# A change to a kernel

A Trainium2 kernel in raw Bass. Each change is traced through the code before it is run; then its result is given, and at the end why.

## The inputs

From the reference program:

~~~python
kernel_name = 'mk_flamingo_gated_d2_seqx_r8_74a391'
~~~

The reference program's inputs, by name, type and shape:

~~~text
x: float32 [8, 128, 128]
ctx_1024: float32 [8, 120, 128]
g_xattn: float32 [2]
g_ffn: float32 [2]
L0_xattn_ln_gamma: float32 [128]
L0_xattn_ln_beta: float32 [128]
L0_xattn_w_q: float32 [128, 1024]
L0_xattn_w_kv: float32 [128, 2048]
L0_xattn_w_out: float32 [1024, 128]
L0_xattn_b_out: float32 [128]
L0_xattn_gate: float32 [1]
L0_ffn_gate_w: float32 [128, 8]
L0_ffn_gate_b: float32 [8]
L0_ffn_w1: float32 [8, 128, 256]
L0_ffn_b1: float32 [8, 256]
L0_ffn_w2: float32 [8, 256, 128]
L0_ffn_b2: float32 [8, 128]
L1_xattn_Wq: float32 [128, 128]
L1_xattn_bq: float32 [128]
L1_xattn_Wk: float32 [128, 128]
L1_xattn_bk: float32 [128]
L1_xattn_Wv: float32 [128, 128]
L1_xattn_bv: float32 [128]
L1_ffn_Wr1: float32 [128, 32]
L1_ffn_br1: float32 [32]
L1_ffn_Wr2: float32 [32, 8]
L1_ffn_br2: float32 [8]
L1_ffn_Ws1: float32 [128, 512]
L1_ffn_bs1: float32 [512]
L1_ffn_Ws2: float32 [512, 128]
L1_ffn_bs2: float32 [128]
L1_ffn_We1: float32 [8, 128, 512]
L1_ffn_be1: float32 [8, 512]
L1_ffn_We2: float32 [8, 512, 128]
L1_ffn_be2: float32 [8, 128]
~~~

## The kernel

This version passes the check below. Parts that the changes do not touch are left out, as marked.

~~~python
import concourse.bass as bass
from concourse import mybir
from contextlib import ExitStack
F32 = mybir.dt.float32
F32R = mybir.dt.float32r
BF16 = mybir.dt.bfloat16
I32 = mybir.dt.int32
U32 = mybir.dt.uint32
ALU = mybir.AluOpType
ACT = mybir.ActivationFunctionType
AX = mybir.AxisListType.X
BANKS = 8
EPS = 1e-5
def flamingo_kernel(nc: bass.Bass, t, out: bass.AP):
    B, TOK, C = t["x"].shape
    SK = t["ctx_1024"].shape[1]
    INNER = t["L0_xattn_w_q"].shape[1]
    DH = 64
    H = INNER // DH
    CH = INNER // 128
    N = B * TOK
    HALF = N // 2
    HB = B // 2
    KHALF = HB * SK
    SCALE0 = float(DH) ** -0.5
    SCALE1 = float(C) ** -0.5
    E = t["L0_ffn_w1"].shape[0]
# ... lines 28 to 32 left out
    HG = 4
    GROUPS = H // HG
    STEPS = B * GROUPS
    TILES = 2 * HALF // 128 + E - 1
    TG = 4
    TGROUPS = -(-TILES // TG)
    SLOTS = TILES * 128
    PAGES = HALF // 128
    RING = 3
    CW = C + 2
    FREE = 1 + 2 * HALF
    def group_tiles(g):
        return range(TG * g, min(TG * (g + 1), TILES))
    LT, LPV, LY = 3, 4, 7
    X0, X0N = "x", "x normed"
    schedule = []
    def expert_units(p):
        return [(1, p, e) for e in range(E)]
    def route_items(n, p):
        return [("logits", n, p), ("top", n, p), ("hot", n, p), ("weights", n, p), ("wT", n, p), ("b2", n, p)]
    def tile_items(lag=2):
        for j in range(TILES + lag):
            if j < TILES:
                if j % TG == TG - 2 and j // TG + 1 < TGROUPS:
                    schedule.append(("gT", j // TG + 1))
                schedule.append(("upt", j))
            if j >= lag:
                schedule.append(("dnt", j - lag))
    def norm_items(n, p):
        return [("stats", n, p), ("xhat", n, p), ("xT", n, p)]
    AHEAD = 7
# ... lines 64 to 70 left out
        def some():
            if rest:
                schedule.extend(rest.pop(0))
# ... lines 74 to 81 left out
    def parts_of(unit):
        return [("part", *unit, i) for i in range(HB)]
    def add_second_units(mine, between, last, into_last):
        rest = list(between)
        summed = []
        def some():
            if rest:
                schedule.extend(rest.pop(0))
        for unit in mine:
            schedule.extend(("up", *unit, c) for c in range(0, HC1 // 2))
            if last is not None and last[0] == 1:
                schedule.append(("down", *last))
                last = None
            schedule.extend(summed)
            some()
            schedule.extend(("up", *unit, c) for c in range(HC1 // 2, HC1))
            some()
            if last is not None:
                schedule.extend(parts_of(last)[0:HB // 2])
                some()
# ... lines 102 to 111 left out
    def one_by_one(items):
        return [[item] for item in items]
# ... lines 114 to 145 left out
    def with_gaps(items, after):
        return [part for item in items for part in ([[item], []] if item[0] in after else [[item]])]
    attend1 = {p: with_gaps(norm_items(2, p) + [("q1", p), ("s1", p), ("s1exp", p), ("pT1", p), ("o1", p)], ("xhat",))
               for p in range(2)}
# ... lines 150 to 155 left out
    chain = [[]] + attend1[0] + into_ff1
    chain = [(rest[k] if k < len(rest) else []) + items for k, items in enumerate(chain)]
    chain = [splits[k:k + 1] + items for k, items in enumerate(chain)]
    chain[0] = [("consts",)] + chain[0]
# ... lines 160 to 172 left out
    tile_items()
    add_second_units(behind_tiles, [], None, [])
    schedule.insert(-1, ("comb",))
    def by_scalar(item):
        return item[0] == "v0" or item[2] == 1 or (item[0] == "q0" and item[1] % 2 == 1)
    def part_key(item):
        _, n, p, e, i = item
        return ("down2" if (n, p, e) == units[-1] and i >= HB // 2 else "down", n, p, e)
    fill_at = {}
    fills_of_bank = [0] * BANKS
    def plan(key, bank):
        fill_at[key] = (bank, fills_of_bank[bank])
        fills_of_bank[bank] += 1
    FILLS = ("ctxT", "cols", "v0", "k0", "xT", "q0", "logits", "wT", "b2", "k1", "v1", "q1", "s1", "pT1", "o1",
# ... lines 187 to 190 left out
    for item in schedule:
        if item[0] in FILLS and 0 <= step < STEPS + LY - 1:
            spare = (4, 6) if item[0] == "q0" else (0, 1) if item[0] == "up" else (6,)
            plan(item, spare[turn % len(spare)])
            turn += 1
# ... lines 196 to 215 left out
    with ExitStack() as ctx:
        def sb(name, shape, dt=F32):
            return ctx.enter_context(nc.sbuf_tensor(f"{name}_sb", shape, dt))
        def sem(name):
            return ctx.enter_context(nc.semaphore(name))
        bank = [ctx.enter_context(nc.psum_tensor(f"bank{i}", [128, 512], F32)) for i in range(BANKS)]
        bank_full = [sem(f"bank_full{i}") for i in range(BANKS)]
        bank_read = [sem(f"bank_read{i}") for i in range(BANKS)]
        def ps(key):
            return bank[fill_at[key][0]]
        def full(key):
            return bank_full[fill_at[key][0]]
        def read(key):
            return bank_read[fill_at[key][0]]
        def wait_full(eng, key):
            b, n = fill_at[key]
            eng.wait_ge(bank_full[b], n + 1)
        def wait_read(eng, key):
            b, n = fill_at[key]
            eng.wait_ge(bank_read[b], n + 1)
        def open_bank(eng, key):
            b, n = fill_at[key]
            if n:
                eng.wait_ge(bank_read[b], n)
            return bank[b]
# ... lines 241 to 243 left out
        xnT_hi, xnT_lo = sb("xnT_hi", [C, N], F32R), sb("xnT_lo", [C, N], F32R)
        xhat_wide = sb("xhat", [128, B, CW])
        xhat = xhat_wide[:, :, 0:C]
        xnT = sb("xnT", [C, N])
        w_q = sb("w_q", [C, INNER])
# ... lines 249 to 260 left out
        ROW_G = ROW_BS1 + HC1
        ROWS = ROW_G + 5
# ... lines 263 to 278 left out
        mv = sb("mv", [128, B, 2])
        veps = sb("veps", [128, B])
        rstd = sb("rstd", [128, B])
        logits = sb("logits", [128, B, E])
        probs = sb("probs", [128, B, E])
        small = sb("small", [128, B])
        small2 = sb("small2", [128, B])
        psum1 = sb("psum1", [128, B])
        top = sb("top", [128, B, 8])
        top_at = sb("top_at", [128, B, 8], U32)
        top_atf = sb("top_atf", [128, B, 8])
        topw = sb("topw", [128, B, 2])
        wts = sb("wts", [128, B, E])
        wtsT = ctx_tok[0:E, :, :].rearrange("p b c -> p (b c)")
        with ExitStack() as turn1:
            def sb1(name, shape, dt=F32):
                return turn1.enter_context(nc.sbuf_tensor(f"{name}_sb", shape, dt))
            ctxT_hi, ctxT_lo = sb1("ctxT_hi", [C, B * SK], F32R), sb1("ctxT_lo", [C, B * SK], F32R)
        with ExitStack() as turn1:
            w1_hi, w1_lo = sb1("w1_hi", [C, E, HID0], F32R), sb1("w1_lo", [C, E, HID0], F32R)
        w1_after = sb("w1_after", [C, 2 * E * HID0])
        with ExitStack() as turn1:
            w_q_hi, w_q_lo = sb1("w_q_hi", [C, INNER], F32R), sb1("w_q_lo", [C, INNER], F32R)
        hot = sb("hot", [128, 2, B, E])
        hotw = sb("hotw", [128, 2, HB, E])
        pT0_all = sb("pT0", [128, 2, HG, 128])
        pT0_own = pT0_all[0:SK]
        p0_ring = sb("p0", [128, 4, HG, SK])
        negmax = sb("negmax", [128, 2, HG])
        sum0 = sb("sum0", [128, 2, HG])
        recip0 = sb("recip0", [128, 2, HG])
        p0 = [p0_ring[:, (i + 2) % 4] for i in range(4)]
        with ExitStack() as turn1:
            w_v_hi, w_v_lo = sb1("w_v_hi", [C, INNER], F32R), sb1("w_v_lo", [C, INNER], F32R)
            w_k_hi, w_k_lo = sb1("w_k_hi", [C, INNER], F32R), sb1("w_k_lo", [C, INNER], F32R)
        with ExitStack() as turn1:
            qT = sb1("qT", [128, CH, N])
            kT = sb1("kT", [128, CH, B * SK])
            v0 = sb1("v0", [SK, B, H, DH])
        we1 = sb("we1", [C, E + 1, HID1])
        we1_hi, we1_lo = sb("we1_hi", [C, E + 1, HID1], F32R), sb("we1_lo", [C, E + 1, HID1], F32R)
        be1 = sb("be1", [E, HID1])
        before_m = sb("before_m", [128, 128], BF16)
        ones_m = sb("ones_m", [128, 128], BF16)
        lower_e = sb("lower_e", [128, E, E])
        iota_j = sb("iota_j", [128, TILES])
        iota_p = sb("iota_p", [128, 1])
        filled = sb("filled", [128, PAGES])
        sel = sb("sel", [128, HB + 1, E], BF16)
        more = sb("more", [128, E, PAGES])
        tiles_of = sb("tiles_of", [128, E])
        lowers = sb("lowers", [128, E, E])
        start_of = sb("start_of", [128, E])
        slot_of = sb("slot_of", [128, HB, E])
        slot_k = sb("slot_k", [128, 2, HB, E])
        slot_f = sb("slot_f", [128, 2, HB])
        slots = sb("slots", [128, 2, HB], I32)
        targets = sb("targets", [128, TILES], I32)
        target_f = sb("target_f", [128, TILES])
        second = sb("second", [128, TILES])
        pad_f = sb("pad_f", [128, TILES])
        free_row = sb("free_row", [128, TILES])
        skipped = sb("skipped", [128, E])
        page_of = sb("page_of", [128, TILES], I32)
        page_f = sb("page_f", [128, TILES])
        past = sb("past", [128, TILES, E])
        tile_ef = sb("tile_ef", [128, TILES])
        tile_e = sb("tile_e", [128, TILES], I32)
        tile_hot = sb("tile_hot", [E, TILES])
        bias_t = sb("bias_t", [128, HC1, TILES])
        comb_w = sb("comb_w", [128, HB, 2])
        hT = sb("hT", [128, 2, HC1, HALF])
        q1T = sb("q1T", [C, N])
        k1T = sb("k1T", [C, B * SK])
        v1 = sb("v1", [SK, B, C])
        r1T = sb("r1T", [R1, N])
        p1 = p0_ring[:].rearrange("p r h k -> p (r h) k")[:, 0:B, :]
        pT1 = w_out[0:SK]
        oT = w_kv[:, :].rearrange("p (r c q) -> p r c q", r=2, q=128)
        def w1_tile(j):
            per = E * HID0 // HID1
            if j < per:
                return w1[:].rearrange("p e h -> p (e h)")[:, HID1 * j:HID1 * (j + 1)]
            if j < 2 * per:
                return w2[:].rearrange("p e k c -> p (e k c)")[:, HID1 * (j - per):HID1 * (j - per + 1)]
            return w1_after[:, HID1 * (j - 2 * per):HID1 * (j - 2 * per + 1)]
        x_rows_wide = w_kv[:, 0:TILES * CW].rearrange("p (j c) -> p j c", c=CW)
        x_rows = x_rows_wide[:, :, 0:C]
        y_of = w_q[:, :].rearrange("p (k b c) -> p k b c", k=2, c=C)
        xsT = pT0_all[:].rearrange("p r h q -> p r (h q)")
        hT_t = p0_ring[:].rearrange("p r h k -> p (r h k)")[:, 0:RING * HC1 * 128] \
            .rearrange("p (r c q) -> p r c q", r=RING, q=128)
        xs_hbm = nc.dram_tensor("xs_hbm", (E * HALF + 128, CW), F32).ap()
        ys_hbm = nc.dram_tensor("ys_hbm", (FREE + SLOTS, C), F32).ap()
        pT0_in_w_q = w_q[0:SK, :].rearrange("p (r h q) -> p r h q", r=2, q=128)
        pT0 = [pT0_own[:, 0], pT0_own[:, 1], pT0_in_w_q[:, 0], pT0_in_w_q[:, 1]]
        split_turn = {0: 0, 1: 2, 3: 4}
        parts = {
            "w_v": (w_kv[:, INNER:], w_v_hi[:], w_v_lo[:]),
            "w_k": (w_kv[:, 0:INNER], w_k_hi[:], w_k_lo[:]),
            "w_q": (w_q[:], w_q_hi[:], w_q_lo[:]),
            "w1": tuple(w[:].rearrange("p e h -> p (e h)") for w in (w1, w1_hi, w1_lo)),
            "we1": tuple(w[:].rearrange("p e h -> p (e h)") for w in (we1, we1_hi, we1_lo)),
        }
        loaded = {}
        for name in ("ctx_0", "ctx_1", "x", "w_v", "w_k", "w_q", "w_out", "cols", "w1", "w2", "we1", "we2", "wqkv1",
                     "router", "rows", "b_out", "gates", "be1", "xs_clear"):
            loaded[name] = sem(f"loaded_{name}")
        zeroed = sem("zeroed")
        ident_ready = sem("ident_ready")
        consts_ready = sem("consts_ready")
        exps0_ready = sem("exps0_ready")
        bias0_ready = sem("bias0_ready")
        recip_ready = sem("recip_ready")
        tanh_ready = sem("tanh_ready")
        dve_chain = sem("dve_chain")
        pool_chain = sem("pool_chain")
        var_ready = sem("var_ready")
        rstd_ready = sem("rstd_ready")
        xhat_ready = sem("xhat_ready")
        probs_ready = sem("probs_ready")
        probs1_ready = sem("probs1_ready")
        bias1_ready = sem("bias1_ready")
        hi_ready = sem("hi_ready")
        lo_ready_dve = sem("lo_ready_dve")
        lo_ready_pool = sem("lo_ready_pool")
        x_split = sem("x_split")
        ctx_split = sem("ctx_split")
        x_ready = sem("x_ready")
        router_in = sem("router_in")
        router_exp = sem("router_exp")
        weights_ready = sem("weights_ready")
        stored = sem("stored")
        w1_landed = [sem(f"w1_landed{j}") for j in range(TILES)]
        xs_landed = [sem(f"xs_landed{j}") for j in range(TILES)]
        scattered = sem("scattered")
        gathered = [sem(f"gathered{i}") for i in range(HB)]
        tables_ready = sem("tables_ready")
        sel_ready = sem("sel_ready")
        tile_e_ready = sem("tile_e_ready")
        tile_e_map = sem("tile_e_map")
        tile_hot_ready = sem("tile_hot_ready")
        slots_ready = sem("slots_ready")
        targets_ready = sem("targets_ready")
        returned = sem("returned")
        def split_cols(name, i):
            width = HID0 if name == "w1" else 512
            return slice(width * i, width * (i + 1))
        def half_of(p):
            if isinstance(p, tuple):
                return slice(*p)
            return slice(HB * p, HB * (p + 1))
        def bcast_rows(src, rows):
            return src.rearrange("(a n) -> a n", a=1).partition_broadcast(rows)
        block = ctx.enter_context(nc.Block())
        LOAD_COUNT = {"cols": 8, "rows": 4, "gates": 3, "router": 5, "wqkv1": 3, "we1": 2, "we2": 2}
        def wait_loaded(eng, name):
            eng.wait_ge(loaded[name], 16 * LOAD_COUNT.get(name, 1))
        row = lambda v: v.rearrange("(a n) -> a n", a=1)
        @block.sync
        def _(sp):
            def load(dst, src, name):
                sp.dma_start(dst, src).then_inc(loaded[name], 16)
            load(ctx_tok[:, 0:HB], t["ctx_1024"][0:HB].rearrange("b s c -> s b c"), "ctx_0")
            load(w_kv[:, INNER:], t["L0_xattn_w_kv"][:, INNER:], "w_v")
            load(ctx_tok[:, HB:B], t["ctx_1024"][HB:B].rearrange("b s c -> s b c"), "ctx_1")
            load(x[:], t["x"].rearrange("b s c -> s b c"), "x")
            load(w_kv[:, 0:INNER], t["L0_xattn_w_kv"][:, 0:INNER], "w_k")
            load(w_q[:], t["L0_xattn_w_q"], "w_q")
            sp.wait_ge(zeroed, 1)
            load(col_rows[ROW_B1:ROW_BE1, :], t["L0_ffn_b1"].rearrange("e (k p) -> (e k) p", p=128), "cols")
            load(col_rows[ROW_BE1:ROW_BS1, :], t["L1_ffn_be1"].rearrange("e (k p) -> (e k) p", p=128), "cols")
            load(col_rows[ROW_BS1:ROW_G, :], t["L1_ffn_bs1"].rearrange("(k p) -> k p", p=128), "cols")
            load(col_rows[GAMMA:GAMMA + 1, :], row(t["L0_xattn_ln_gamma"]), "cols")
            load(col_rows[BETA:BETA + 1, :], row(t["L0_xattn_ln_beta"]), "cols")
            load(col_rows[BQ:BQ + 1, :], row(t["L1_xattn_bq"]), "cols")
            load(col_rows[BK:BK + 1, :], row(t["L1_xattn_bk"]), "cols")
            load(col_rows[BR1:BR1 + 1, 0:R1], row(t["L1_ffn_br1"]), "cols")
            load(gates[:, 0:2], bcast_rows(t["g_xattn"], 128), "gates")
            load(gates[:, 2:4], bcast_rows(t["g_ffn"], 128), "gates")
            load(gates[:, 4:5], bcast_rows(t["L0_xattn_gate"], 128), "gates")
            load(b_out_row[:], bcast_rows(t["L0_xattn_b_out"], 128), "b_out")
            load(w_out[:], t["L0_xattn_w_out"].rearrange("(k p) c -> p k c", p=128), "w_out")
            load(w1[:], t["L0_ffn_w1"].rearrange("e c h -> c e h"), "w1")
            load(w2[:], t["L0_ffn_w2"].rearrange("e (k p) c -> p e k c", p=128), "w2")
            load(we2[:, 0:E], t["L1_ffn_We2"].rearrange("e (k p) c -> p e k c", p=128), "we2")
            load(we2[:, E], t["L1_ffn_Ws2"].rearrange("(k p) c -> p k c", p=128), "we2")
            load(xs_hbm.rearrange("(j s) c -> s j c", s=64),
                 zero_rows.unsqueeze(1).broadcast_to([64, E * HALF // 64 + 2, CW]), "xs_clear")
            wait_full(sp, ("s0", STEPS - 1))
            wait_full(sp, ("o0", STEPS - 1))
            load(we1[:, 0, :], t["L1_ffn_Ws1"], "we1")
            load(we1[:, 1:], t["L1_ffn_We1"].rearrange("e c h -> c e h"), "we1")
            load(be1[:], t["L1_ffn_be1"], "be1")
            e_regs = [ctx.enter_context(sp.register(f"w1_of_tile{j}")) for j in range(TILES)]
            page_regs = [ctx.enter_context(sp.register(f"page_of_tile{j}")) for j in range(TILES)]
            sp.wait_ge(tile_e_ready, 1)
            sp.reg_load(e_regs, tile_e[0:1, :])
            sp.reg_load(page_regs, page_of[0:1, :])
            wait_read(sp, ("down", 1, 1, E - 1))
            def load_w1(js):
                for j in js:
                    e = sp.snap(e_regs[j], min_val=0, max_val=E - 1)
                    sp.dma_start(w1_tile(j), t["L1_ffn_We1"][bass.ds(e, 1), :, :].rearrange("a c h -> (a c) h")) \
                        .then_inc(w1_landed[j], 16)
            load_w1(range(0, TG))
            sp.wait_ge(scattered, 16 * 2 * HB)
            pages = xs_hbm.rearrange("(j s) c -> j s c", s=128)
            for g in range(TGROUPS):
                for j in group_tiles(g):
                    page = sp.snap(page_regs[j], min_val=0, max_val=E * PAGES)
                    sp.dma_start(x_rows_wide[:, j, :], pages[bass.ds(page, 1), :, :].rearrange("a s c -> (a s) c")) \
                        .then_inc(xs_landed[j], 16)
                load_w1(range(TG * (g + 1), min(TG * (g + 2), TILES)))
            sp.wait_ge(returned, 16 * TILES)
            for i in range(HB):
                for k in range(2):
                    at = HALF * k + 1 + 128 * i
                    sp.dma_start(y_of[:, k, i, :], ys_hbm[at:at + 128, :]).then_inc(gathered[i], 16)
            for i, b in enumerate([*range(HB, B), *range(0, HB, 2)]):
                sp.wait_ge(x_ready, i + 1 if b >= HB else HB + b + 1)
                sp.dma_start(out[b], x[:, b, :]).then_inc(stored, 16)
            sp.wait_ge(stored, 16 * B)
        @block.gpsimd
        def _(pool):
            nc.gpsimd.memset(col_rows_all[:], 0.0).then_inc(zeroed, 1)
            nc.gpsimd.memset(ident[:], 0.0).then_inc(pool_chain, 1)
            pool.wait_ge(pool_chain, 1)
            nc.gpsimd.affine_select(out=ident[:], in_=ident[:], compare_op=ALU.not_equal, fill=1.0,
                                    base=0, pattern=[[-1, 128]], channel_multiplier=1).then_inc(ident_ready, 1)
            nc.gpsimd.memset(minus_half[:], -0.5).then_inc(consts_ready, 1)
            for e in range(E):
                nc.gpsimd.memset(iota_e[:, e:e + 1], float(e)).then_inc(consts_ready, 1)
            pool.wait_ge(consts_ready, E + 1)
            def load(dst, src, name):
                pool.dma_start(dst, src).then_inc(loaded[name], 16)
            late = [
                (bv_row[:], bcast_rows(t["L1_xattn_bv"], SK), "rows"),
                (bs2_row[:], bcast_rows(t["L1_ffn_bs2"], 128), "rows"),
                (gate_b_row[:], bcast_rows(t["L0_ffn_gate_b"], 128), "rows"),
                (br2_row[:], bcast_rows(t["L1_ffn_br2"], 128), "rows"),
                (gate_w[:], t["L0_ffn_gate_w"], "router"),
                (wr1[:], t["L1_ffn_Wr1"], "router"),
                (wr2[:], t["L1_ffn_Wr2"], "router"),
                (b2_0[:], t["L0_ffn_b2"], "router"),
                (b2_1[:], t["L1_ffn_be2"], "router"),
                (wqkv1[:, 0], t["L1_xattn_Wq"], "wqkv1"),
                (wqkv1[:, 1], t["L1_xattn_Wk"], "wqkv1"),
                (wqkv1[:, 2], t["L1_xattn_Wv"], "wqkv1"),
            ]
            norms = splits = 0
            for item in schedule:
                if item[0] == "split":
                    splits += 1
                    if item[1] != "w_v":
                        raw, hi, lo = parts[item[1]]
                        at = split_cols(*item[1:])
                        pool.wait_ge(hi_ready, splits)
                        nc.gpsimd.tensor_tensor(lo[:, at], raw[:, at], hi[:, at].bitcast(F32), ALU.subtract) \
                            .then_inc(lo_ready_pool, 1)
                    if item == ("split", "w_q", 1):
                        for load_args in late[:4]:
                            load(*load_args)
                elif item[0] == "attend" and 0 <= item[1] - 1 < STEPS:
                    j = item[1] - 1
                    pool.wait_ge(recip_ready, j + 1)
                    nc.gpsimd.tensor_tensor(p0[j % 4], p0[j % 4], recip0[:, j % 2, :].unsqueeze(2)
                                            .broadcast_to([128, HG, SK]), ALU.mult).then_inc(probs_ready, 1)
                    if 8 <= j < len(late) + 4:
                        load(*late[j - 4])
                elif item[0] == "consts":
                    wait_full(pool, ("s0", STEPS - 1))
                    wait_full(pool, ("o0", STEPS - 1))
                    nc.gpsimd.memset(ones_m[:], 1.0).then_inc(pool_chain, 1)
                    nc.gpsimd.memset(lowers[:], 1.0).then_inc(pool_chain, 1)
                    pool.wait_ge(pool_chain, 3)
                    nc.gpsimd.affine_select(out=before_m[:], in_=ones_m[:], compare_op=ALU.is_gt, fill=0.0,
                                            base=0, pattern=[[1, 128]], channel_multiplier=-1) \
                        .then_inc(tables_ready, 1)
                    nc.gpsimd.affine_select(out=lower_e[:], in_=lowers[:], compare_op=ALU.is_gt, fill=0.0,
                                            base=0, pattern=[[1, E], [-1, E]], channel_multiplier=0) \
                        .then_inc(tables_ready, 1)
                    for j in range(TILES):
                        nc.gpsimd.memset(iota_j[:, j:j + 1], float(j)).then_inc(tables_ready, 1)
                    for m in range(PAGES):
                        nc.gpsimd.memset(filled[:, m:m + 1], 128.0 * m).then_inc(tables_ready, 1)
                    nc.gpsimd.memset(sel[:, HB, :], 0.0).then_inc(tables_ready, 1)
                    for b in range(HB):
                        nc.gpsimd.iota(xhat_wide[:, HB + b, C:C + 1], [[0, 1]], base=1 + 128 * b, channel_multiplier=1,
                                       allow_small_or_imprecise_dtypes=True).then_inc(tables_ready, 1)
                    nc.gpsimd.iota(free_row[:], [[128, TILES]], base=FREE, channel_multiplier=1,
                                   allow_small_or_imprecise_dtypes=True).then_inc(tables_ready, 1)
                elif item[0] == "scatter":
                    i = item[1]
                    if i == 0:
                        pool.wait_ge(slots_ready, 1)
                        pool.wait_ge(loaded["xs_clear"], 16)
                    else:
                        pool.wait_ge(scattered, 16 * 2 * i)
                    for k in range(2):
                        pool.indirect_dma_start(
                            out=xs_hbm, out_offset=bass.IndirectOffsetOnAxis(
                                ap=slots[:, k, i:i + 1].bitcast(U32), axis=0),
                            in_=xhat_wide[:, HB + i, :], in_offset=None).then_inc(scattered, 16)
                elif item[0] == "dnt":
                    j = item[1]
                    pool.wait_ge(targets_ready, j // TG + 1)
                    wait_read(pool, item)
                    pool.indirect_dma_start(
                        out=ys_hbm, out_offset=bass.IndirectOffsetOnAxis(
                            ap=targets[:, j:j + 1].bitcast(U32), axis=0),
                        in_=x_rows[:, j, :], in_offset=None).then_inc(returned, 16)
                elif item[0] == "stats":
                    p = item[2]
                    bs = half_of(p)
                    norms += 1
                    pool.wait_ge(var_ready, norms)
                    nc.gpsimd.tensor_tensor(rstd[:, bs], veps[:, bs], minus_half[:, bs], ALU.pow) \
                        .then_inc(rstd_ready, 1)
        @block.scalar
        def _(act):
            def copy_out(key, dst, src):
                wait_full(act, key)
                nc.scalar.copy(dst, src).then_inc(read(key), 1)
            shifted = biases1 = 0
            gates_done = False
            for item in schedule:
                kind = item[0]
                if kind == "split":
                    name, i = item[1:]
                    raw, hi, lo = parts[name]
                    at = split_cols(name, i)
                    wait_loaded(act, name)
                    nc.scalar.copy(hi[:, at], raw[:, at]).then_inc(hi_ready, 1)
                elif kind == "v0":
                    _, b, p = item
                    copy_out(item, v0[:, b, H // 2 * p:H // 2 * (p + 1), 0:DH],
                             ps(item)[0:SK, :].rearrange("p (h d) -> p h d", d=DH))
                elif kind == "k0" and item[2] == 1:
                    if not gates_done:
                        gates_done = True
                        wait_loaded(act, "gates")
                        nc.scalar.activation(tanhs[:], gates[:], ACT.Tanh).then_inc(tanh_ready, 1)
                    copy_out(item, kT[:, item[1], KHALF:2 * KHALF], ps(item)[:, 0:KHALF])
                elif kind == "q0" and by_scalar(item):
                    _, c, p = item
                    wait_full(act, item)
                    nc.scalar.mul(qT[:, c, HALF * p:HALF * (p + 1)], ps(item)[:, :], SCALE0).then_inc(read(item), 1)
                elif kind == "attend":
                    i = item[1]
                    j = i - LT
                    if 0 <= j < STEPS:
                        if j >= 4:
                            wait_full(act, ("o0", (j - 4) | 1))
                        copy_out(("pT0", j), pT0[j % 4],
                                 ps(("pT0", j))[0:SK, :].rearrange("p (h q) -> p h q", h=HG))
                    j = i - LPV
                    if 0 <= j < STEPS and j % 2:
                        b, half = j // GROUPS, (j % GROUPS) // 2
                        if b >= 2:
                            wait_full(act, ("y0", b - 2))
                        copy_out(("o0", j), oT[:, b % 2, half * CH // 2:(half + 1) * CH // 2, :],
                                 ps(("o0", j))[:, :].rearrange("p (c q) -> p c q", q=128))
                    if i < STEPS and i % 2 == 0:
                        wait_read(act, ("s0", i))
                        nc.scalar.activation(p0[i % 4], p0[i % 4], ACT.Exp) \
                            .then_inc(exps0_ready, 1)
                    elif i < STEPS:
                        act.wait_ge(bias0_ready, i // 2 + 1)
                        if i >= 4:
                            wait_full(act, ("pT0", i - 4))
                        for h in range(HG):
                            last = nc.scalar.activation(p0[i % 4][:, h, :], ps(("s0", i))[:, SK * h:SK * (h + 1)],
                                                        ACT.Exp, bias=negmax[:, 1, h:h + 1])
                        last.then_inc(read(("s0", i)), 1)
                elif (kind == "logits" and item[1] == 1) or kind == "lexp":
                    bs = half_of(item[2])
                    shifted += 1
                    act.wait_ge(router_in, shifted)
                    nc.scalar.activation(probs[:, bs], logits[:, bs], ACT.Exp).then_inc(router_exp, 1)
                elif kind == "tau":
                    bs = half_of(item[1])
                    shifted += 1
                    act.wait_ge(router_in, shifted)
                    nc.scalar.activation(small[:, bs], small2[:, bs], ACT.Exp, scale=0.5).then_inc(router_exp, 1)
                elif kind == "s1exp":
                    p = item[1]
                    key = ("s1", p)
                    biases1 += 1
                    act.wait_ge(bias1_ready, biases1)
                    for i, b in enumerate(range(HB * p, HB * (p + 1))):
                        nc.scalar.activation(p1[:, b, :], ps(key)[:, SK * i:SK * (i + 1)], ACT.Exp,
                                             bias=small[:, b:b + 1], accum_out=psum1[:, b:b + 1]) \
                            .then_inc(read(key) if i == HB - 1 else probs1_ready, 1)
                elif kind == "up":
                    _, n, p, e, c = item
                    u = unit_at[(n, p, e)]
                    if u >= 2:
                        wait_full(act, ("down", *units[u - 2]))
                    wait_full(act, item)
                    if n == 1:
                        col = ROW_B1 + e * HC0 + c
                    else:
                        col = (ROW_BE1 + e * HC1 if e < E else ROW_BS1) + c
                    nc.scalar.activation(hT[:, u % 2, c, :], ps(item)[:, :], ACT.Relu if n == 1 else ACT.Silu,
                                         bias=cols[:, col:col + 1]).then_inc(read(item), 1)
                elif kind == "upt":
                    j = item[1]
                    if j >= RING:
                        wait_full(act, ("dnt", j - RING))
                    if j == 0:
                        wait_read(act, ("bias",))
                    wait_full(act, item)
                    for c in range(HC1):
                        last = nc.scalar.activation(hT_t[:, j % RING, c, :], ps(item)[:, 128 * c:128 * (c + 1)],
                                                    ACT.Silu, bias=bias_t[:, c, j:j + 1])
                    last.then_inc(read(item), 1)
            for b in range(1, HB, 2):
                act.wait_ge(x_ready, HB + b + 1)
                act.dma_start(out[b], x[:, b, :]).then_inc(stored, 16)
        @block.vector
        def _(dve):
            chain = [0]
            def link(ins):
                chain[0] += 1
                ins.then_inc(dve_chain, 1)
                dve.wait_ge(dve_chain, chain[0])
            def copy_out(key, dst, src):
                wait_full(dve, key)
                nc.vector.tensor_copy(dst, src).then_inc(read(key), 1)
            def split_two(raw, hi, lo, signal):
                link(nc.vector.tensor_copy(hi, raw))
                nc.vector.tensor_tensor(lo, raw, hi.bitcast(F32), ALU.subtract).then_inc(signal, 1)
            def attend(i):
                if i < STEPS:
                    key = ("s0", i)
                    s = ps(key)[:, 0:HG * SK].rearrange("p (h k) -> p h k", h=HG)
                    wait_full(dve, key)
                    if i % 2 and i >= 2:
                        wait_read(dve, ("s0", i - 2))
                    if i % 2:
                        nc.vector.tensor_reduce(negmax[:, 1, :], s, AX, ALU.max, negate=True).then_inc(bias0_ready, 1)
                    else:
                        link(nc.vector.tensor_reduce(negmax[:, 0, :], s, AX, ALU.max))
                        if i >= 4:
# ... lines 724 to 727 left out
                if 0 <= j < STEPS:
                    if j % 2:
                        wait_read(dve, ("s0", j))
                    else:
                        dve.wait_ge(exps0_ready, j // 2 + 1)
                    link(nc.vector.tensor_reduce(sum0[:, j % 2, :], p0[j % 4], AX, ALU.add))
# ... lines 734 to 750 left out
            for item in schedule:
# ... lines 752 to 771 left out
                elif kind == "q0" and not by_scalar(item):
                    wait_full(dve, item)
                    nc.vector.tensor_scalar(qT[:, item[1], 0:HALF], ps(item)[:, :], SCALE0, None, ALU.mult) \
                        .then_inc(read(item), 1)
                elif kind == "stats":
                    _, n, p = item
                    src = xhat if n == X0N else x
                    bs = half_of(p)
                    for b in range(bs.start, bs.stop):
# ... lines 781 to 784 left out
                    link(last)
                    nc.vector.tensor_scalar(veps[:, bs], mv[:, bs, 1], EPS, None, ALU.add).then_inc(var_ready, 1)
                elif kind == "xhat":
                    _, n, p = item
                    src = xhat if n == X0N else x
                    norms += 1
                    dve.wait_ge(rstd_ready, norms)
# ... lines 792 to 794 left out
                    if n == X0:
                        link(last)
                    else:
                        last.then_inc(xhat_ready, 1)
                elif kind == "xT":
# ... lines 800 to 802 left out
                    if n == 0:
                        wait_read(dve, ("cols",))
                        nc.vector.tensor_scalar(dst, ps(item)[:, :], cols[:, GAMMA:GAMMA + 1],
                                                cols[:, BETA:BETA + 1], ALU.mult, ALU.add).then_inc(read(item), 1)
                    else:
                        nc.vector.tensor_copy(dst, ps(item)[:, :]).then_inc(read(item), 1)
                    if n in split_turn:
# ... lines 810 to 812 left out
                elif kind == "xbias":
                    if item[1] == 0:
# ... lines 815 to 817 left out
                        bias, gate, bs = b_out_row, gA[:, 0:1], slice(0, B)
                    else:
                        wait_loaded(dve, "rows")
                        bias, gate, bs = bs2_row, tanhs[:, 3:4], half_of(item[2])
# ... lines 822 to 826 left out
                elif kind == "logits":
                    _, n, p = item
                    bs = half_of(p)
                    lg = ps(item)[:, 0:HB * E].rearrange("p (b e) -> p b e", e=E)
                    bias = (gate_b_row if n == 1 else br2_row)[:].unsqueeze(1).broadcast_to([128, HB, E])
                    wait_full(dve, item)
                    nc.vector.tensor_tensor(logits[:, bs], lg, bias, ALU.add).then_inc(read(item), 1)
# ... lines 834 to 856 left out
                elif kind == "hot":
# ... lines 858 to 865 left out
                    if n == 3 and p == 1:
                        dve.wait_ge(tables_ready, 2 + TILES + PAGES + 1 + HB + 1)
                        link(nc.vector.tensor_scalar(xhat_wide[:, bs, C + 1], top_atf[:, bs, 1], 1.0, None, ALU.add))
                        nc.vector.tensor_tensor(sel[:, 0:HB, :], hot[:, 0, bs], hot[:, 1, bs], ALU.add) \
                            .then_inc(sel_ready, 1)
                elif kind == "weights":
                    _, n, p = item
                    bs = half_of(p)
                    gate = tanhs[:, 2:3] if n == 1 else tanhs[:, 3:4]
                    if n == 3:
                        exps += 1
                        dve.wait_ge(router_exp, exps)
                        link(nc.vector.tensor_scalar(small2[:, bs], small[:, bs], 1.0, None, ALU.add))
                        link(nc.vector.reciprocal(topw[:, bs, 0], small2[:, bs]))
                        link(nc.vector.tensor_tensor(topw[:, bs, 1], topw[:, bs, 0], small[:, bs], ALU.mult))
                        if p == 1:
                            nc.vector.tensor_scalar(comb_w[:], topw[:, bs, :], gate, None, ALU.mult)
                    tw = topw if n == 3 else top
                    for k in range(2):
                        last = nc.vector.tensor_tensor(hotw[:, k], hot[:, k, bs],
                                                       tw[:, bs, k:k + 1].broadcast_to([128, HB, E]), ALU.mult)
                    link(last)
                    link(nc.vector.tensor_tensor(wts[:, bs], hotw[:, 0], hotw[:, 1], ALU.add))
                    nc.vector.tensor_scalar(wts[:, bs], wts[:, bs], gate, None, ALU.mult).then_inc(weights_ready, 1)
                    weight_sets += 1
                    dve.wait_ge(weights_ready, weight_sets)
# ... lines 892 to 917 left out
                elif kind == "pages":
# ... lines 919 to 924 left out
                    dve.wait_ge(tile_e_map, 1)
                    nc.vector.tensor_scalar(page_of[:], page_f[:], float(E * PAGES), None, ALU.min) \
                        .then_inc(tile_e_ready, 1)
                    link(nc.vector.tensor_tensor(lowers[:, 0, :], ident[:, 0:E], iota_e[:], ALU.mult))
                    link(nc.vector.tensor_reduce(iota_p[:], lowers[:, 0, :], AX, ALU.add))
                    nc.vector.tensor_scalar(tile_hot[:], tile_ef[0:E, :], iota_p[0:E, 0:1], None, ALU.is_equal) \
                        .then_inc(tile_hot_ready, 1)
                elif kind == "bias":
# ... lines 933 to 971 left out
                elif kind == "k1":
                    p = item[1]
                    wait_full(dve, item)
                    nc.vector.tensor_scalar(k1T[:, KHALF * p:KHALF * (p + 1)], ps(item)[:, 0:KHALF],
                                            cols[:, BK:BK + 1], None, ALU.add).then_inc(read(item), 1)
                elif kind == "v1":
                    wait_full(dve, item)
# ... lines 979 to 1000 left out
                elif kind == "o1":
# ... lines 1002 to 1005 left out
                    link(nc.vector.reciprocal(small[:, bs], psum1[:, bs]))
                    link(nc.vector.tensor_scalar(small[:, bs], small[:, bs], tanhs[:, 1:2], None, ALU.mult))
                    wait_full(dve, item)
                    for i, b in enumerate(range(bs.start, bs.stop)):
# ... lines 1010 to 1014 left out
                elif kind == "down":
                    _, n, p, e = item
                    wait_full(dve, item)
                    for i, b in enumerate(range(HB * p, HB * (p + 1))):
                        key = part_key(("part", n, p, e, i)) if n == 3 else item
                        if key != item and i == HB // 2:
                            wait_full(dve, key)
                        w = wts[:, b, e:e + 1] if e < E else tanhs[:, 3:4]
                        last = nc.vector.scalar_tensor_tensor(out=x[:, b, :], in0=ps(key)[:, C * i:C * (i + 1)],
                                                              scalar=w, in1=x[:, b, :], op0=ALU.mult, op1=ALU.add)
# ... lines 1025 to 1030 left out
        def _(pe):
# ... lines 1032 to 1085 left out
            def first(name):
                if name not in seen:
                    seen.add(name)
                    wait_loaded(pe, name)
            def product(dst, lhsT, rhs, cols_l, cols_r):
                (lh, ll), (rh, rl) = lhsT, rhs
                nc.tensor.matmul(dst, lh[:, cols_l], rl[:, cols_r], start=True, stop=False)
                nc.tensor.matmul(dst, lh[:, cols_l], rh[:, cols_r], start=False, stop=False)
                return nc.tensor.matmul(dst, ll[:, cols_l], rh[:, cols_r], start=False, stop=True)
# ... lines 1095 to 1100 left out
            for item in schedule:
# ... lines 1102 to 1134 left out
                elif kind == "v0":
# ... lines 1136 to 1138 left out
                    if b < 2:
                        last = nc.tensor.matmul(dst[0:SK, :], ctxT[:, SK * b:SK * (b + 1)],
                                                w_kv[:, INNER + 512 * p:INNER + 512 * (p + 1)],
                                                start=True, stop=True)
                    else:
                        pe.wait_ge(lo_ready_dve, p + 1)
                        pe.wait_ge(ctx_split, b // HB + 1)
# ... lines 1146 to 1165 left out
                elif kind == "logits":
                    _, n, p = item
                    first("router")
                    wait_read(pe, ("xT", n, p) if n == 1 else ("r1", p))
                    src, w = (xnT, gate_w) if n == 1 else (r1T, wr2)
                    for i in range(HB):
                        b = HB * p + i
# ... lines 1173 to 1180 left out
                elif kind == "b2":
                    _, n, p = item
                    wait_read(pe, ("wT", n, p))
                    for i in range(HB):
                        b = HB * p + i
                        last = nc.tensor.matmul(dst[:, C * i:C * (i + 1)], wtsT[:, 128 * b:128 * (b + 1)],
                                                (b2_0 if n == 1 else b2_1)[:], start=True, stop=True)
                elif kind == "k1":
                    p = item[1]
# ... lines 1190 to 1211 left out
                elif kind == "pT1":
                    for i in range(HB):
                        if i < HB - 1:
                            probs1 += 1
                            pe.wait_ge(probs1_ready, probs1)
                        else:
                            wait_read(pe, ("s1", item[1]))
                        last = nc.tensor.transpose(dst[0:SK, 128 * i:128 * (i + 1)], p1[:, HB * item[1] + i, :],
# ... lines 1220 to 1234 left out
                elif kind == "up":
                    _, n, p, e, c = item
                    pe.wait_ge(x_split, split_turn[n] + p + 1)
                    if n == 1:
                        pe.wait_ge(lo_ready_pool, 4 + e + 1)
                        at = HID0 * e + 128 * c
                    else:
                        i = (e + 1) % (E + 1)
                        pe.wait_ge(lo_ready_pool, 4 + E + i + 1)
                        at = HID1 * i + 128 * c
                    last = product(dst[:, :], parts["w1" if n == 1 else "we1"][1:], xn_parts, slice(at, at + 128),
                                   slice(HALF * p, HALF * (p + 1)))
                elif kind == "rank":
# ... lines 1248 to 1296 left out
_OUT = ((8, 128, 128), "float32")
def kernel(**inputs):
# ... lines 1299 to 1304 left out
    for name, value in inputs.items():
        a = _np.ascontiguousarray(value)
        arrays[f"in_{name}"] = a
        tensors[name] = nc.dram_tensor(f"in_{name}", a.shape, _mybir.dt.from_np(a.dtype),
                                       kind="ExternalInput").ap()
    out = nc.dram_tensor("out_0", _OUT[0], _mybir.dt.from_np(_np.dtype(_OUT[1])), kind="ExternalOutput").ap()
# ... lines 1311 to 1314 left out
~~~

## The check

Each version is built for the chip and then run in the instruction-level simulator with its race detector on. The run must end, and the outputs must be finite and agree with the reference within bounds. A version can fail by a data race, a semaphore race, a deadlock, NaN or inf, wrong values, a read of memory that it has not written, or a refusal by the build. The simulator fills memory that was never written with NaN and refuses most reads of bytes that still belong to an earlier tile.

## Change 1, to the kernel above

~~~diff
--- before.py
+++ after.py
@@ -411,7 +411,7 @@
         stored = sem("stored")
         w1_landed = [sem(f"w1_landed{j}") for j in range(TILES)]
         xs_landed = [sem(f"xs_landed{j}") for j in range(TILES)]
-        scattered = sem("scattered")
+        scattered = [sem(f"scattered{k}") for k in range(2)]
         gathered = [sem(f"gathered{i}") for i in range(HB)]
         tables_ready = sem("tables_ready")
         sel_ready = sem("sel_ready")
@@ -481,8 +481,11 @@
                     e = sp.snap(e_regs[j], min_val=0, max_val=E - 1)
                     sp.dma_start(w1_tile(j), t["L1_ffn_We1"][bass.ds(e, 1), :, :].rearrange("a c h -> (a c) h")) \
                         .then_inc(w1_landed[j], 16)
+            for k in range(2):
+                sp.wait_ge(scattered[k], 16 * (HB - 1))
             load_w1(range(0, TG))
-            sp.wait_ge(scattered, 16 * 2 * HB)
+            for k in range(2):
+                sp.wait_ge(scattered[k], 16 * HB)
             pages = xs_hbm.rearrange("(j s) c -> j s c", s=128)
             for g in range(TGROUPS):
                 for j in group_tiles(g):
@@ -573,13 +576,13 @@
                     if i == 0:
                         pool.wait_ge(slots_ready, 1)
                         pool.wait_ge(loaded["xs_clear"], 16)
-                    else:
-                        pool.wait_ge(scattered, 16 * 2 * i)
                     for k in range(2):
+                        if i:
+                            pool.wait_ge(scattered[k], 16 * i)
                         pool.indirect_dma_start(
                             out=xs_hbm, out_offset=bass.IndirectOffsetOnAxis(
                                 ap=slots[:, k, i:i + 1].bitcast(U32), axis=0),
-                            in_=xhat_wide[:, HB + i, :], in_offset=None).then_inc(scattered, 16)
+                            in_=xhat_wide[:, HB + i, :], in_offset=None).then_inc(scattered[k], 16)
                 elif item[0] == "dnt":
                     j = item[1]
                     pool.wait_ge(targets_ready, j // TG + 1)
~~~

### Trace

1. The diff, hunk by hunk.
 - Hunk 1 turns the single semaphore `scattered` into a list of two, indexed by `k`. No tensor changes.
 - Hunk 2, on SP, adds waits `scattered[k] >= 16 * (HB - 1)` before `load_w1(range(0, TG))`. It replaces the total wait `16 * 2 * HB` with two waits of `16 * HB`, ahead of the page loads from `xs_hbm`.
 - Hunk 3, on the Pool queue, removes the wait `scattered >= 16 * 2 * i`. It adds `if i: pool.wait_ge(scattered[k], 16 * i)` before each indirect DMA, which now increments `scattered[k]`. Tensors involved are `slots[:, k, i]`, `xhat_wide[:, HB + i, :]` and `xs_hbm`.

2. Sizes. `_OUT` is (8, 128, 128), so B = 8, HB = 4, HALF = 512 and PAGES = 4. There are four scatter trips, i = 0..3, with two DMAs each. Each `scattered[k]` receives 4 x 16 = 64. The thresholds are 16, 32, 48 on Pool, 48 and then 64 on SP. The old total was 128, now split 64 + 64, and every threshold is reachable.

3. Pool trips by hand.
 - i = 0: waits `slots_ready` and `loaded["xs_clear"]`, then issues (k0,i0) and (k1,i0) with no count wait.
 - i = 1: waits `scattered[0] >= 16`, issues (k0,i1); waits `scattered[1] >= 16`, issues (k1,i1).
 - i = 3: waits 48 on each, and issues each last DMA after its own wait.
 Can a wait be met by a mixture of increments? The Trainium skill's DMA page warns that two DMAs in flight on one semaphore can fill each other's count. Here the next DMA on `scattered[k]` is issued only after the full count of its predecessor on that same semaphore, so only one is ever in flight per semaphore. Count 16*i on `scattered[k]` therefore means exactly the first i DMAs of that k. The old form had two in flight on one semaphore and was sound only because it waited for their sum.

4. The lost cross-order. Formerly (k0,i+1) was issued after (k1,i) had landed. Now (k0,1) can be in flight beside (k1,0). Can they write the same bytes of `xs_hbm`? The old code already left (k0,i) and (k1,i) unordered, so whole-tensor overlap is not what keeps them apart; the question is the rows. A row is a slot for one token and one chosen expert. Among the tables that go into it are `before_m` (strictly earlier partitions) and `sel` per batch, and `E * HALF + 128` rows leave HALF per expert. The two choices of one token are separate columns `hot[:, 0]` and `hot[:, 1]`. Tokens of batch i as second choice and of batch i+1 as first choice may share an expert. Their rank must then differ, and that ranking is in lines partly left out. The printed rule they must obey already holds inside one trip: first and second choices of different tokens in batch i can pick one expert and go out unordered. Furthermore, overlap across batches would overwrite a token's row even when ordered, giving a wrong result before the change. Unique rows close the question.

5. Sources of the scatters. `xhat_wide[:, HB + i, :]` and `slots` are only read by the DMAs, and here these reads need no order against each other. Their writers precede `slots_ready`, which is awaited at i = 0 on the same queue before every later issue. The added columns C and C+1 come from the Pool `iota` (behind `tables_ready`) and from DVE before `sel_ready`. The change moves none of these.

6. The clear of `xs_hbm`. The wait for `xs_clear` stays inside `if i == 0`, ahead of both k. Later trips follow it in the Pool program, so no scatter can pass the clear.

7. The number of DMAs outstanding on the Pool queue. When (k0,i+1) goes out, (k0,i) is complete and at most (k1,i) remains; when (k1,i+1) goes out, only (k0,i+1) remains. The maximum is two, as before, so the descriptor carveout sees no new depth.

8. SP's read side. `pages[bass.ds(page, 1)]` can read any row written by either k. Both waits of 64 stand ahead of it. Reaching 64 on one semaphore needs all four DMAs of that k, so all eight have landed.

9. SP's early wait at 48. Does the last DMA's increment make it ambiguous? The fourth DMA of each k is issued only after 48 has been reached, so 48 is met by the first three alone. If SP arrives late it sees up to 64, still satisfying `wait_ge`; nothing clears these semaphores.

10. Could the early wait close a cycle? SP now holds `load_w1(range(0, TG))` until three scatters per k have landed. Scatters need `slots_ready`, `xs_clear` (issued far earlier by SP) and Pool's preceding schedule items. `slots_ready` needs DVE and PE routing work. `upt` items are the tile matmuls that consume `w1_tile(j)` together with the page rows, and those rows in `xs_landed` already needed all eight scatters. A scatter scheduled behind tile work needing them would have hung already. Layer-1 second-network units read `we1` and `w1_hi`, loaded before this point. The exact lines waiting on `w1_landed` are left out; no printed line before the scatters waits on it. `reg_load` and `tile_e_ready` precede the new wait and do not depend on it.

11. Overwrite hazard of `load_w1`: the targets of `load_w1(range(0, TG))`, all in `w1`, are written later than before, still after `wait_read(sp, ("down", 1, 1, E - 1))`. Delay only strengthens that order.

12. Names and resources. One semaphore is added. The named ones come to roughly a hundred against the 256 on the core, of which some are reserved. All printed uses of `scattered` are indexed: two on SP, one wait and one increment on Pool. A use in left-out lines cannot be seen.

13. Weighing. The riskiest new access is (k0,i+1) writing `xs_hbm` beside (k1,i), closed by distinct rows as in step 4. The SP reads are closed by `sp.wait_ge(scattered[k], 16 * HB)` for both k. No fault is found on the printed lines, and the forecast is that the run ends with right values.

Verdict before the run: it passes the check (chance of passing: 91 in 100).

### Result

The version passed the check. It also gave the right result on a Trainium2 chip.

## Why change 1 passed

A near version failed with a semaphore race:

~~~text
SemaphoreRace: Pool (I-520) waits for semaphore $190 scattered >= 16, which can be met by Pool (I-514) (incremented it to 16) and also by Pool (I-517) (incremented it to 32): on hardware the wait may pass after either.
~~~

From that version to this one:

~~~diff
--- before.py
+++ after.py
@@ -412,5 +412,5 @@
         w1_landed = [sem(f"w1_landed{j}") for j in range(TILES)]
         xs_landed = [sem(f"xs_landed{j}") for j in range(TILES)]
-        scattered = sem("scattered")
+        scattered = [sem(f"scattered{k}") for k in range(2)]
         gathered = [sem(f"gathered{i}") for i in range(HB)]
         tables_ready = sem("tables_ready")
@@ -482,7 +482,9 @@
                     sp.dma_start(w1_tile(j), t["L1_ffn_We1"][bass.ds(e, 1), :, :].rearrange("a c h -> (a c) h")) \
                         .then_inc(w1_landed[j], 16)
-            sp.wait_ge(scattered, 16 * 6)
+            for k in range(2):
+                sp.wait_ge(scattered[k], 16 * (HB - 1))
             load_w1(range(0, TG))
-            sp.wait_ge(scattered, 16 * 2 * HB)
+            for k in range(2):
+                sp.wait_ge(scattered[k], 16 * HB)
             pages = xs_hbm.rearrange("(j s) c -> j s c", s=128)
             for g in range(TGROUPS):
@@ -577,9 +579,9 @@
                     for k in range(2):
                         if i:
-                            pool.wait_ge(scattered, 16 * (2 * i + k - 1))
+                            pool.wait_ge(scattered[k], 16 * i)
                         pool.indirect_dma_start(
                             out=xs_hbm, out_offset=bass.IndirectOffsetOnAxis(
                                 ap=slots[:, k, i:i + 1].bitcast(U32), axis=0),
-                            in_=xhat_wide[:, HB + i, :], in_offset=None).then_inc(scattered, 16)
+                            in_=xhat_wide[:, HB + i, :], in_offset=None).then_inc(scattered[k], 16)
                 elif item[0] == "dnt":
                     j = item[1]
~~~

The easiest place to break was the Pool wait before each indirect DMA. The change lets the first-choice DMA of trip i+1 go out while the second-choice DMA of trip i may still be in flight.

With one semaphore per `k`, `pool.wait_ge(scattered[k], 16 * i)` stands before the only next increment of that semaphore. So 16 * i can be reached only by the first i DMAs of that `k`. SP's 48 is exact for the same reason, and its two waits for 64 cover all eight DMAs before the pages are read.

The near version kept one `scattered` and waited for `16 * (2 * i + k - 1)`. At i = 1, k = 0 that is 16, with both trip 0 DMAs in flight. The message names the Pool wait for 16 and two incrementers, I-514 and I-517, likely those two DMAs. SP's `16 * 6` had the same weakness by the code: the first DMA of trip 3 went out after a wait for 80, so the sixth and seventh could both be in flight (not named by the message).

The deciding rule is in the message: the wait must not be one that either of two DMAs in flight can meet; the DMA page of the Trainium skill warns of the same and advises one semaphore per in-flight slot. The kernel before the change had two in flight too, protected by waiting for their sum, `16 * 2 * i`.

The trace in hindsight. The forecast was right. Step 3 decided it, with step 9 for SP's early wait.

Step 10 has a false part: "Layer-1 second-network units read `we1` and `w1_hi`". The printed `up` branch takes `parts["w1" if n == 1 else "we1"][1:]`, so units with n other than 1 read `we1_hi` and `we1_lo`. The cycle argument does not rest on it.

Step 4 rested on left-out lines: how `slots` is computed is not printed, so distinct rows were inferred. Step 10 also leaned on unseen waits on `w1_landed`. The clean run settles both for the simulator: no race between the overlapping scatters and no deadlock. The chip run gave the right result as well.

To carry over. When a wait for all DMAs in flight on a shared semaphore is loosened to let some overlap, check for each wait whether an outstanding DMA that it does not count can supply its count; if so, give each overlapping stream its own semaphore, for example with one DMA in flight on it at a time.
